# Group-normalised softmax attention with projection, NF4 dequantisation and a second layer

A Trainium2 kernel in raw Bass, and a series of changes to it. Each change is traced through the code, then its result is given.

`layer0` runs eight batches of group normalisation, eight-head softmax attention and a projection with residual, and dequantises NF4 weights alongside; `layer1` consumes its results. Each batch is a loop of 32 units, one pair of heads by one block of 128 keys, with the Q, K, V, projection and group-norm products filled into two spare PSUM banks as `FILL` lists them. Operands are split into HI and LO parts, and each `split_product` sums the three pairs in `SPLITS`. TensorE multiplies, ScalarE takes exponentials and HI parts, VectorE takes maxima, inverse sums and LO parts, GpSimd scales the values, and the sync engine issues the DMAs. Counted semaphores order the engines; raw weights are staged in `probs` and `x_ring` before the loop needs those buffers.

## The inputs

The reference program's inputs, by name, type and shape:

~~~text
x: float32 [8, 512, 32, 32]
L0_conv_gn_w: float32 [512]
L0_conv_gn_b: float32 [512]
L0_conv_w_qkv: float32 [1536, 512]
L0_conv_b_qkv: float32 [1536]
L0_conv_w_proj: float32 [512, 512]
L0_conv_b_proj: float32 [512]
L1_attn_W_qkv: float32 [1536, 512]
L1_attn_b_qkv: float32 [1536]
L1_attn_W_out: float32 [512, 512]
L1_attn_b_out: float32 [512]
L1_ffn_qidx: int32 [512, 512]
L1_ffn_scales: float32 [4096]
L1_ffn_W: float32 [512, 512]
~~~

## The kernel

This version passes the check below. Parts that the changes do not touch are left out, as marked.

~~~python
from contextlib import ExitStack
import concourse.bass as bass
import numpy as np
from concourse import mybir
F32 = mybir.dt.float32
F32R = mybir.dt.float32r
I32 = mybir.dt.int32
ALU = mybir.AluOpType
ACT = mybir.ActivationFunctionType
AX_X = mybir.AxisListType.X
P = 128
B, C, L = 8, 512, 1024
CH = C // P
HEADS = 8
HD = C // HEADS
PAIRS = HEADS // 2
HALF = 512
SC = L // P
UNITS = PAIRS * SC
NF4_W = C * C // B // P
GROUPS = 32
GN_EPS = 1e-5
LN_EPS = 1e-5
HI, LO = 0, 1
SPLITS = ((HI, HI), (HI, LO), (LO, HI))
# ... lines 26 to 29 left out
QK_ORDER = [("Q", 0, 0), ("K", 0, 0), ("Q", 0, 1), ("K", 0, 1), ("K", 1, 0), ("Q", 1, 0), ("Q", 1, 1), ("K", 1, 1),
            ("Q", 2, 0), ("K", 2, 0), ("Q", 2, 1), ("K", 2, 1), ("Q", 3, 0), ("K", 3, 0), ("Q", 3, 1), ("K", 3, 1)]
def QK(kind, pair, half, rel=0):
    return ("QK", rel, QK_ORDER.index((kind, pair, half)))
def V(s, rel=0):
    return ("V", rel, s)
def H(j):
    return ("H", -1, j)
WHOLE = (0, 1)
FILL = {
# ... lines 40 to 47 left out
    8 * 3: [(QK("K", 3, 1), WHOLE)],
    8 * 3 + 5: [(QK("Q", 0, 0, 1), WHOLE), (QK("K", 0, 0, 1), WHOLE)],
    8 * 3 + 6: [(QK("Q", 0, 1, 1), WHOLE), (V(0, 1), WHOLE)],
    8 * 3 + 7: [(V(1, 1), WHOLE), (V(2, 1), WHOLE)],
}
for _p in (1, 2):
    FILL[8 * _p] = [(QK("K", _p, 1), (0,))]
    FILL[8 * _p + 1] = [(QK("K", _p, 1), (1,))]
    FILL[8 * _p + 2] = [(QK("Q", _p + 1, 0), (0,))]
    FILL[8 * _p + 3] = [(QK("Q", _p + 1, 0), (1,))]
    FILL[8 * _p + 4] = [(QK("K", _p + 1, 0), WHOLE)]
    FILL[8 * _p + 5] = [(QK("Q", _p + 1, 1), (0,))]
    FILL[8 * _p + 6] = [(QK("Q", _p + 1, 1), (1,))]
G1, G2 = ("G", 1, 0), ("G", 1, 1)
FILL[8 * 2 + 3].append((G1, WHOLE))
FILL[8 * 2 + 6].append((G2, WHOLE))
TILES = [t for k in range(UNITS) for t, parts in FILL.get(k, []) if 1 in parts]
NEXT_QKV = [t for k in range(24, UNITS) for t, _ in FILL.get(k, []) if t[1] == 1]
def deferred(k):
    return k % SC < SC - 1 and len(FILL.get(k, [])) == 1 and 1 in FILL[k][0][1]
W_PROJ_SPLIT = 3
GN_STATS = {9: 0, 11: 1, 13: 2, 15: 3}
GN_AGGREGATE, GN_POWER, GN_AFFINE = 16, 22, 24
GN_SCALE = {24: (0, 1), 26: (2,), 27: (3,)}
GN_LO = {25: (0,), 26: (1,), 27: (2,), 28: (3,)}
def exists(tile, b):
    if not isinstance(b, int):
        return True
    return {-1: tile[1] == 1, 0: tile[1] != -1, B - 1: tile[1] != 1, B: tile[1] == -1}.get(b, True)
def bank_of(tile):
    return TILES.index(tile) % 2
def bank_user_before(tile, b):
    n = TILES.index(tile)
    for m in range(n - 2, n - 2 * len(TILES), -2):
        prev, prev_b = TILES[m % len(TILES)], b + m // len(TILES)
        if isinstance(prev_b, int) and prev_b < -1:
            return None
        if exists(prev, prev_b):
            return prev, prev_b + prev[1]
    return None
assert len(TILES) % 2 == 0
FFN0, FFN1, NEXT0, NEXT1 = range(4)
BESIDE_LAST_BATCH = {
# ... lines 91 to 97 left out
BESIDE_LAST_PROJECTION = {
# ... lines 99 to 105 left out
def layer0(nc, sem, x, w_qk_t, w_v_t, w_proj_t, b_v, vectors, group_mean, qidx, scales, t_dram, w_lora_dram):
    ctx = ExitStack()
    def sb(name, shape, dt=F32):
        return ctx.enter_context(nc.sbuf_tensor(name, shape, dt))
    with ctx:
        wv = sb("wv", [P, 2, CH, C], F32R)
        wqk = sb("wqk", [P, 2, CH, 2 * C], F32R)
        xn = sb("xn", [P, 2, CH, L], F32R)
        kk = sb("kk", [P, 2, 2, L], F32R)
        v_sb = sb("v_sb", [P, SC, C])
        probs = sb("probs", [P, 2, 2, L])
        qq = sb("qq", [P, 2, 2, L], F32R)
        wp = sb("wp", [P, 2, CH, C], F32R)
        a_sb = sb("a_sb", [P, 2, CH, L], F32R)
        x_ring = sb("x_ring", [P, 2, L])
# ... lines 121 to 127 left out
        BQ, BK, BP, GW, GB = range(5)
        bq_scaled = sb("bq_scaled", [P, CH])
        gmat = sb("gmat", [P, P])
        neg_half = sb("neg_half", [P, CH])
        neg_max = sb("neg_max", [P, 2, 2])
        row_sum = sb("row_sum", [P, 2, 2])
        inv_sum = sb("inv_sum", [P, 2, 2])
        st = sb("st", [P, CH, 2, 6])
        mv = sb("mv", [P, CH, 2])
        g_mean = sb("g_mean", [P, CH])
        dev = sb("dev", [P, CH])
        dev2 = sb("dev2", [P, CH])
        spread = sb("spread", [P, CH])
        var_eps = sb("var_eps", [P, CH])
        rstd = sb("rstd", [P, CH])
        g_scale = sb("g_scale", [P, CH])
        g_tmp = sb("g_tmp", [P, CH])
        g_shift = sb("g_shift", [P, CH])
        x0 = v_sb[:, :, :].rearrange("p (i h) n -> p i (h n)", i=CH)
        raw_qk = probs[:, :, :, :].rearrange("p a b l -> p (a b l)").rearrange("p (c n) -> p c n", c=CH)
        raw_v = x_ring[:, :, :].rearrange("p a (b n) -> p (a b) n", b=2)
        raw_p = raw_v
        s_ps = [ctx.enter_context(nc.psum_tensor(f"scores{h}", [P, L], F32)) for h in range(2)]
        pv_ps = ctx.enter_context(nc.psum_tensor("pv_ps", [P, L], F32))
        fill_ps = [ctx.enter_context(nc.psum_tensor(f"fill{i}", [P, HALF], F32)) for i in range(2)]
        const_loaded, bv_loaded, weights_split = sem("const_loaded"), sem("bv_loaded"), sem("weights_split")
        qk_loaded, wv_loaded, wp_loaded = sem("w_qk_loaded"), sem("w_v_loaded"), sem("w_proj_loaded")
        x0_loaded = [sem(f"x0_loaded{i}") for i in range(CH)]
        weights_hi = sem("weights_hi")
        const_made = sem("const_made")
        stats_loaded = [sem(f"stats_loaded{i}") for i in range(2)]
        norm_loaded = [sem(f"norm_loaded{i}") for i in range(2)]
        res_loaded = [sem(f"res_loaded{i}") for i in range(2)]
        late_loaded = [sem(f"late_res_loaded{i}") for i in range(CH)]
        stats_done, gn_aggregated, gn_chain = sem("stats_done"), sem("gn_aggregated"), sem("gn_chain")
        gn_power_in, gn_power_out, gn_affine = sem("gn_power_in"), sem("gn_power_out"), sem("gn_affine")
        x_scaled, xn_hi_done, xn_done = sem("x_scaled"), sem("xn_hi_done"), sem("xn_done")
        ready = {k: sem(f"{k}_tile_ready") for k in ("QK", "V", "H", "G")}
        evacuated = {k: sem(f"{k}_tile_evacuated") for k in ("QK", "V", "H", "G")}
        qk_hi_done = sem("qk_hi_done")
        k_copied = [sem(f"k_copied{h}") for h in range(2)]
        scores_ready = [sem(f"scores_ready{h}") for h in range(2)]
# ... lines 170 to 174 left out
        nf4_q_loaded, nf4_scale_loaded, nf4_done, nf4_stored = (sem("nf4_q_loaded"), sem("nf4_scale_loaded"), sem("nf4_done"),
                                                                sem("nf4_stored"))
        per_batch = {"QK": 16, "V": 8, "H": 8, "G": 2}
        def count(tile, b):
            return per_batch[tile[0]] * b + tile[2] + 1
        def wait(eng, s, value):
            if not isinstance(value, int) or value > 0:
                eng.wait_ge(s, value)
        def chunk(b, i):
            return x0[:, i, :] if isinstance(b, int) and b == 0 else x_ring[:, i % 2, :]
        def body_loop(eng, body):
            body(0)
            with eng.Fori(1, B - 1) as b:
                body(b)
            body(B - 1)
        def sync(sp, loads, late_res):
            def load_stats(b, i):
                if i >= 2:
                    sp.wait_ge(stats_done, CH * b + i - 1)
                elif isinstance(b, int) and b == 1:
                    sp.wait_ge(weights_split, 4)
                elif not isinstance(b, int) or b > 1:
                    sp.wait_ge(t_stored[i], 32 * (b - 1))
                sp.dma_start(x_ring[:, i % 2, :], x[b, i * P:(i + 1) * P, :]).then_inc(stats_loaded[i % 2], 16)
            def load_norm(b, i):
                if i >= 2:
                    sp.wait_ge(xn_done, CH * b + i - 1)
                else:
                    sp.wait_ge(stats_done, CH * b + i + 3)
                sp.dma_start(x_ring[:, i % 2, :], x[b, i * P:(i + 1) * P, :]).then_inc(norm_loaded[i % 2], 16)
            def load_residual(b, i):
                if i >= 2:
                    sp.wait_ge(t_stored[i % 2], 32 * b + 16)
                else:
                    sp.wait_ge(xn_done, CH * (b + 1) + i + 3)
                sp.dma_start(x_ring[:, i % 2, :], x[b, i * P:(i + 1) * P, :]).then_inc(res_loaded[i % 2], 16)
            def store_t(b, o):
                sp.wait_ge(evacuated["H"], 8 * b + 2 * o + 2)
                src = late_res[o] if isinstance(b, int) and b == B - 1 else x_ring[:, o % 2, :]
                sp.dma_start(t_dram[b, o * P:(o + 1) * P, :], src).then_inc(t_stored[o % 2], 16)
            def load_nf4_indices(b):
                if not isinstance(b, int) or b > 0:
                    sp.wait_ge(nf4_done, 32 * b - 2)
                sp.dma_start(nf4_q[:, :], qidx[b]).then_inc(nf4_q_loaded, 16)
            def load_nf4_scales(b):
                sp.dma_start(nf4_scale[:, :], scales[b]).then_inc(nf4_scale_loaded, 16)
            def store_nf4(b):
                sp.wait_ge(nf4_done, 32 * b + 32)
                sp.dma_start(w_lora_dram[b], nf4_w[:, :]).then_inc(nf4_stored, 16)
            def copy_k(b, pair, half):
                sp.wait_ge(evacuated["QK"], count(QK("K", pair, half), b))
                cols = slice(half * HALF, (half + 1) * HALF)
                sp.dma_start(kk[64:128, 0, :, cols].bitcast(F32), kk[0:64, 0, :, cols].bitcast(F32)).then_inc(k_copied[half], 16)
                sp.dma_start(kk[0:64, 1, :, cols].bitcast(F32), kk[64:128, 1, :, cols].bitcast(F32)).then_inc(k_copied[half], 16)
            sp.dma_start(gmat[:, :], group_mean).then_inc(const_loaded, 16)
            sp.dma_start(bias[:, :, :], vectors).then_inc(const_loaded, 16)
            for i in range(CH):
                sp.dma_start(x0[:, i, :], x[0, i * P:(i + 1) * P, :]).then_inc(x0_loaded[i], 16)
            sp.dma_start(raw_qk, w_qk_t.rearrange("(c p) n -> p c n", p=P)).then_inc(qk_loaded, 16)
            sp.dma_start(raw_v, w_v_t.rearrange("(c p) n -> p c n", p=P)).then_inc(wv_loaded, 16)
            sp.dma_start(bv_rows[:, :], b_v.partition_broadcast(P)).then_inc(bv_loaded, 16)
            sp.wait_ge(weights_split, 3)
            sp.dma_start(raw_p, w_proj_t.rearrange("(c p) n -> p c n", p=P)).then_inc(wp_loaded, 16)
            load_nf4_indices(0)
            load_nf4_scales(0)
            copy_k(0, 0, 0)
            def body(b):
                first, last = isinstance(b, int) and b == 0, isinstance(b, int) and b == B - 1
                copy_k(b, 0, 1)
                if not first:
                    load_residual(b - 1, 0)
                    load_residual(b - 1, 1)
                    store_t(b - 1, 0)
                copy_k(b, 1, 0)
                if not first:
                    load_residual(b - 1, 2)
                    store_t(b - 1, 1)
                    load_residual(b - 1, 3)
                    store_t(b - 1, 2)
                    store_t(b - 1, 3)
                if not last:
                    load_stats(b + 1, 0)
                    load_stats(b + 1, 1)
                copy_k(b, 1, 1)
                if not last:
                    load_stats(b + 1, 2)
                    load_stats(b + 1, 3)
                else:
                    sp.wait_ge(ready["V"], 8 * B)
                    loads("wv spent")
                copy_k(b, 2, 0)
                copy_k(b, 2, 1)
                if not last:
                    load_norm(b + 1, 0)
                    load_norm(b + 1, 1)
                copy_k(b, 3, 0)
                copy_k(b, 3, 1)
                if not last:
                    load_norm(b + 1, 2)
                    load_norm(b + 1, 3)
                    copy_k(b + 1, 0, 0)
                    load_nf4_indices(b + 1)
                    store_nf4(b)
                    load_nf4_scales(b + 1)
                else:
                    for i in range(2):
                        sp.wait_ge(t_stored[i], 32 * b)
                    loads("wqk, xn and x_ring spent")
                    for o in range(CH):
                        if o == 2:
                            sp.wait_ge(scores_ready[1], UNITS * b + 3 * SC)
                        sp.dma_start(late_res[o], x[b, o * P:(o + 1) * P, :]).then_inc(late_loaded[o], 16)
                    store_nf4(b)
# ... lines 288 to 293 left out
        def tensor(pe, step1):
            def split_product(out, stationary, moving, parts, before_last_chunk=None):
                steps = [(c, a, m) for c in range(CH) for a, m in SPLITS]
                cut = len(steps) // 2
                for part in parts:
                    for k in range(part * cut, (part + 1) * cut):
                        c, a, m = steps[k]
                        if k == len(steps) - len(SPLITS) and before_last_chunk:
                            before_last_chunk()
                        mm = pe.matmul(out, stationary(a, c), moving(m, c), start=(k == 0), stop=(k == len(steps) - 1))
                return mm
            def tile(t, b, parts):
                kind, rel, n = t
                if isinstance(b, int) and b == B:
                    out = s_ps[n // 2 % 2][:, n % 2 * HALF:(n % 2 + 1) * HALF]
                    if n >= 4:
                        pe.wait_ge(evacuated["H"], 8 * (B - 1) + n - 3)
                    elif n % 2 == 0:
                        pe.wait_ge(exp_done[n // 2], UNITS * B)
                else:
                    out = fill_ps[bank_of(t)]
                if 0 in parts:
                    before = bank_user_before(t, b) if not isinstance(b, int) or b < B else None
                    if before:
                        wait(pe, evacuated[before[0][0]], count(*before))
                    if kind in ("QK", "V") and rel == 1:
                        pe.wait_ge(xn_done, CH * (b + 2))
                    if kind == "H" and n == 0:
                        pe.wait_ge(a_done, 2 * (PAIRS * b - 1))
                if kind == "QK":
                    which, pair, half = QK_ORDER[n]
                    col = (pair if which == "Q" else PAIRS + pair) * P
                    mm = split_product(out[:, :], lambda a, c: wqk[:, a, c, col:col + P],
                                       lambda m, c: xn[:, m, c, half * HALF:(half + 1) * HALF], parts)
                elif kind == "V":
                    mm = split_product(out[:, :], lambda a, c: xn[:, a, c, n * P:(n + 1) * P],
                                       lambda m, c: wv[:, m, c, :], parts)
                elif kind == "H":
                    o, half = n // 2, n % 2
                    mm = split_product(out[:, :], lambda a, c: wp[:, a, c, o * P:(o + 1) * P],
                                       lambda m, c: a_sb[:, m, c, half * HALF:(half + 1) * HALF], parts,
                                       (lambda: pe.wait_ge(a_done, 2 * PAIRS * b)) if n == 0 else None)
                else:
                    pe.wait_ge(gn_aggregated, 2 * (b + 1) + n + 1)
                    mm = pe.matmul(out[:, 0:CH], gmat[:, :], mv[:, :, 0] if n == 0 else spread[:, :],
                                   start=True, stop=True)
                if 1 in parts:
                    mm.then_inc(ready[kind], 1)
            def scores(b, k, h):
# ... lines 343 to 349 left out
                for half in range(2):
                    for part in (HI, LO):
                        mm = pe.matmul(s_ps[h][:, half * HALF:(half + 1) * HALF],
                                       kk[:, h, part, s * P:(s + 1) * P],
                                       qq[:, pair % 2, h, half * HALF:(half + 1) * HALF],
                                       start=(part == HI), stop=(part == LO))
                mm.then_inc(scores_ready[h], 1)
            def values(b, k):
                s = k % SC
                pe.wait_ge(vs_ready, UNITS * b + k + 1)
                for half in range(2):
                    if s == 0:
                        wait(pe, a_done, 2 * (PAIRS * b + k // SC) - 1 + half)
                    for h in range(2):
                        mm = pe.matmul(pv_ps[64 * h:64 * h + 64, half * HALF:(half + 1) * HALF],
                                       vs[:, k % 2, h * HD:(h + 1) * HD],
                                       probs[:, k % 2, h, half * HALF:(half + 1) * HALF],
                                       start=(s == 0), stop=(s == SC - 1))
                mm.then_inc(pv_done, 1)
# ... lines 369 to 371 left out
            for t in NEXT_QKV:
                pe.wait_ge(weights_split, 3 if t[0] == "V" else 1 if QK_ORDER[t[2]][0] == "Q" else 2)
                tile(t, -1, WHOLE)
            def body(b):
                for k in range(UNITS):
                    fill = [(t, parts) for t, parts in FILL.get(k, []) if exists(t, b)]
                    scores(b, k, 0)
                    between = len(fill) == 1
                    for t, parts in fill[:between]:
                        tile(t, b, parts)
                    scores(b, k, 1)
                    if k > 0:
                        values(b, k - 1)
                    elif not isinstance(b, int) or b > 0:
                        values(b - 1, UNITS - 1)
                    for t, parts in fill[between:]:
                        tile(t, b, parts)
                    if isinstance(b, int) and b == B - 1:
                        for s in BESIDE_LAST_BATCH.get(k, ()):
                            step1(s, -1)
# ... lines 392 to 397 left out
        def scalar(act, step1):
            def evacuate(t, b):
                kind, rel, n = t
                bb = b + rel
                if kind != "QK":
                    return
                which, pair, half = QK_ORDER[n]
                act.wait_ge(ready["QK"], count(t, bb))
                cols = slice(half * HALF, (half + 1) * HALF)
                ps = fill_ps[bank_of(t)]
                if which == "K":
                    wait(act, scores_ready[1], UNITS * bb + SC * (pair - 1) + 4 * (half + 1))
                    dst = [kk[64 * h:64 * h + 64, h, HI, cols] for h in range(2)]
                    add = [bias[64 * h:64 * h + 64, BK, pair:pair + 1] for h in range(2)]
                else:
                    wait(act, scores_ready[1], UNITS * bb + SC * (pair - 1))
                    dst = [qq[64 * h:64 * h + 64, pair % 2, h, cols] for h in range(2)]
                    add = [bq_scaled[64 * h:64 * h + 64, pair:pair + 1] for h in range(2)]
                for h in range(2):
                    ins = nc.scalar.activation(dst[h], ps[64 * h:64 * h + 64, :], ACT.Identity, bias=add[h])
                ins.then_inc(qk_hi_done, 1)
            def exponentials(b, k):
                g = UNITS * b + k
                for h in range(2):
                    act.wait_ge(max_ready[h], g + 1)
                    wait(act, pv_done, g - 1 if not isinstance(g, int) or g > 1 else 0)
                    nc.scalar.activation(probs[:, k % 2, h, :], s_ps[h][:, :], ACT.Exp,
                                         bias=neg_max[:, k % 2, h:h + 1],
                                         accum_out=row_sum[:, k % 2, h:h + 1]).then_inc(exp_done[h], 1)
            def attention_hi(b, pair):
                act.wait_ge(pv_done, UNITS * b + SC * (pair + 1))
                wait(act, ready["H"], 8 * b)
                for half in range(2):
                    cols = slice(half * HALF, (half + 1) * HALF)
                    nc.scalar.activation(a_sb[:, HI, pair, cols], pv_ps[:, cols], ACT.Copy).then_inc(a_hi_done, 1)
            def normalised_hi(b, i):
                act.wait_ge(x_scaled, CH * b + i + 1)
                wait(act, ready["QK"], 16 * b)
                nc.scalar.activation(xn[:, HI, i, :], chunk(b, i), ACT.Copy).then_inc(xn_hi_done, 1)
            act.wait_ge(qk_loaded, 16)
            nc.scalar.activation(wqk[:, HI, :, 0:C], raw_qk[:, :, 0:C], ACT.Copy, scale=0.125).then_inc(weights_hi, 1)
            act.wait_ge(const_made, 2)
            normalised_hi(0, 0)
            normalised_hi(0, 1)
            nc.scalar.activation(wqk[:, HI, :, C:], raw_qk[:, :, C:], ACT.Copy).then_inc(weights_hi, 1)
            normalised_hi(0, 2)
            normalised_hi(0, 3)
            act.wait_ge(wv_loaded, 16)
            nc.scalar.activation(wv[:, HI, :, :], raw_v, ACT.Copy).then_inc(weights_hi, 1)
            for t in NEXT_QKV:
                evacuate(t, -1)
            def body(b):
                last = isinstance(b, int) and b == B - 1
                for k in range(UNITS):
                    exponentials(b, k)
                    if k == W_PROJ_SPLIT and isinstance(b, int) and b == 0:
                        act.wait_ge(wp_loaded, 16)
                        nc.scalar.activation(wp[:, HI, :, :], raw_p, ACT.Copy).then_inc(weights_hi, 1)
                    if k % SC == 0 and k > 0:
                        attention_hi(b, k // SC - 1)
                    elif k == 0 and (not isinstance(b, int) or b > 0):
                        attention_hi(b - 1, PAIRS - 1)
                    for t, parts in FILL.get(k, []):
                        if 1 in parts and exists(t, b):
                            evacuate(t, b)
                    if not last:
                        for i in GN_SCALE.get(k, ()):
                            normalised_hi(b + 1, i)
                    else:
                        for s in BESIDE_LAST_BATCH.get(k, ()):
                            step1(s, -1)
            body_loop(act, body)
            attention_hi(B - 1, PAIRS - 1)
            for j in range(8):
                for s in BESIDE_LAST_PROJECTION.get(j, ()):
                    step1(s, -1)
        def vector(dve, step1, late_res):
            def evacuate(t, b):
                kind, rel, n = t
                bb = b + rel
                late = isinstance(b, int) and b == B
                ps = s_ps[n // 2 % 2][:, n % 2 * HALF:(n % 2 + 1) * HALF] if late else fill_ps[bank_of(t)]
                if kind == "QK":
                    which, pair, half = QK_ORDER[n]
                    dve.wait_ge(qk_hi_done, count(t, bb))
                    cols = slice(half * HALF, (half + 1) * HALF)
                    for h in range(2):
                        rows, other = slice(64 * h, 64 * h + 64), slice(64 - 64 * h, 128 - 64 * h)
                        if which == "K":
                            hi, dst, add = kk[rows, h, HI, cols], kk[rows, h, LO, cols], bias[rows, BK, pair:pair + 1]
                        else:
                            hi, dst = qq[rows, pair % 2, h, cols], qq[other, pair % 2, h, cols]
                            add = bq_scaled[rows, pair:pair + 1]
                        ins = nc.vector.scalar_tensor_tensor(out=dst, in0=ps[rows, :], scalar=add, in1=hi.bitcast(F32),
                                                             op0=ALU.add, op1=ALU.subtract)
                    ins.then_inc(evacuated["QK"], 1)
                elif kind == "V":
                    dve.wait_ge(ready["V"], count(t, bb))
                    wait(dve, vs_ready, UNITS * bb - SC + n + 1 if not isinstance(bb, int) or bb > 0 else 0)
                    nc.vector.tensor_tensor(v_sb[:, n, :], ps[:, :], bv_rows[:, :], ALU.add)\
                        .then_inc(evacuated["V"], 1)
                elif kind == "H":
                    o, half = n // 2, n % 2
                    dve.wait_ge(ready["H"], count(t, bb))
                    if late:
                        dve.wait_ge(late_loaded[o], 16)
                    else:
                        dve.wait_ge(res_loaded[o % 2], 32 * bb + 16 * (o // 2 + 1))
                    slot = (late_res[o] if late else x_ring[:, o % 2, :])[:, half * HALF:(half + 1) * HALF]
                    nc.vector.scalar_tensor_tensor(out=slot, in0=ps[:, :], scalar=bias[:, BP, o:o + 1], in1=slot,
                                                   op0=ALU.add, op1=ALU.add).then_inc(evacuated["H"], 1)
                elif n == 0:
                    group_spread(bb)
                else:
                    dve.wait_ge(ready["G"], count(t, bb))
                    nc.vector.tensor_scalar(var_eps[:, :], ps[:, 0:CH], GN_EPS, None, ALU.add)\
                        .then_inc(evacuated["G"], 1)
# ... lines 515 to 528 left out
            def group_spread(b):
                dve.wait_ge(ready["G"], count(G1, b))
                nc.vector.tensor_copy(g_mean[:, :], fill_ps[bank_of(G1)][:, 0:CH]).then_inc(evacuated["G"], 1)
                dve.wait_ge(evacuated["G"], count(G1, b))
                nc.vector.tensor_tensor(dev[:, :], mv[:, :, 0], g_mean[:, :], ALU.subtract).then_inc(gn_chain, 1)
                dve.wait_ge(gn_chain, 2 * b + 1)
                nc.vector.tensor_tensor(dev2[:, :], dev[:, :], dev[:, :], ALU.mult).then_inc(gn_chain, 1)
                dve.wait_ge(gn_chain, 2 * b + 2)
                nc.vector.tensor_tensor(spread[:, :], dev2[:, :], mv[:, :, 1], ALU.add).then_inc(gn_aggregated, 1)
            def affine(b):
# ... lines 539 to 542 left out
                dve.wait_ge(gn_affine, 3 * b + 2)
                nc.vector.tensor_tensor(g_shift[:, :], bias[:, GB, :], g_tmp[:, :], ALU.subtract).then_inc(gn_affine, 1)
            def scale_x(b, i):
                if not isinstance(b, int) or b > 0:
                    dve.wait_ge(norm_loaded[i % 2], 32 * (b - 1) + 16 * (i // 2 + 1))
                if i == 0:
                    dve.wait_ge(gn_affine, 3 * (b + 1))
                slot = chunk(b, i)
                nc.vector.tensor_scalar(slot, slot, g_scale[:, i:i + 1], g_shift[:, i:i + 1], ALU.mult, ALU.add)\
                    .then_inc(x_scaled, 1)
            def normalised_lo(b, i):
                dve.wait_ge(xn_hi_done, CH * b + i + 1)
                nc.vector.tensor_tensor(xn[:, LO, i, :], chunk(b, i), xn[:, HI, i, :].bitcast(F32),
                                        ALU.subtract).then_inc(xn_done, 1)
            def attention_lo(b, pair):
                for half in range(2):
                    dve.wait_ge(a_hi_done, 2 * (PAIRS * b + pair) + half + 1)
                    cols = slice(half * HALF, (half + 1) * HALF)
                    nc.vector.tensor_tensor(a_sb[:, LO, pair, cols], pv_ps[:, cols], a_sb[:, HI, pair, cols].bitcast(F32),
                                            ALU.subtract).then_inc(a_done, 1)
            def maxima(b, k):
                for h in range(2):
# ... lines 565 to 567 left out
            def inverse_sums(b, k):
                g = UNITS * b + k
                for h in range(2):
                    dve.wait_ge(exp_done[h], g + 1)
                wait(dve, vs_ready, g - 1 if not isinstance(g, int) or g > 1 else 0)
                nc.vector.reciprocal(inv_sum[:, k % 2, :], row_sum[:, k % 2, :]).then_inc(inv_ready, 1)
            nc.vector.memset(neg_half[:, :], -0.5).then_inc(const_made, 1)
            dve.wait_ge(const_loaded, 16 * 2)
            nc.vector.tensor_scalar(bq_scaled[:, :], bias[:, BQ, :], 0.125, None, ALU.mult).then_inc(const_made, 1)
            for i in range(CH):
                statistics(0, i)
            aggregate(0)
            evacuate(G1, -1)
            evacuate(G2, -1)
            affine(0)
            scale_x(0, 0)
            scale_x(0, 1)
            scale_x(0, 2)
            scale_x(0, 3)
            dve.wait_ge(weights_hi, 1)
            nc.vector.scalar_tensor_tensor(out=wqk[:, LO, :, 0:C], in0=raw_qk[:, :, 0:C], scalar=0.125,
                                           in1=wqk[:, HI, :, 0:C].bitcast(F32), op0=ALU.mult, op1=ALU.subtract)\
                .then_inc(weights_split, 1)
            for i in range(CH):
                normalised_lo(0, i)
            dve.wait_ge(weights_hi, 2)
            nc.vector.tensor_tensor(wqk[:, LO, :, C:], raw_qk[:, :, C:], wqk[:, HI, :, C:].bitcast(F32), ALU.subtract)\
                .then_inc(weights_split, 1)
            dve.wait_ge(weights_hi, 3)
            nc.vector.tensor_tensor(wv[:, LO, :, :], raw_v, wv[:, HI, :, :].bitcast(F32), ALU.subtract)\
                .then_inc(weights_split, 1)
            dve.wait_ge(bv_loaded, 16)
            for t in NEXT_QKV:
                evacuate(t, -1)
            def body(b):
                last = isinstance(b, int) and b == B - 1
                for k in range(UNITS):
                    maxima(b, k)
                    if k % SC and deferred(k - 1):
                        evacuate(FILL[k - 1][0][0], b)
                    if not last and k in GN_STATS:
                        statistics(b + 1, GN_STATS[k])
                    if not last:
                        if k == GN_AFFINE:
                            affine(b + 1)
                        for i in GN_LO.get(k, ()):
                            normalised_lo(b + 1, i)
                        for i in GN_SCALE.get(k, ()):
                            scale_x(b + 1, i)
                    inverse_sums(b, k)
                    if k == W_PROJ_SPLIT + 1 and isinstance(b, int) and b == 0:
                        dve.wait_ge(weights_hi, 4)
                        nc.vector.tensor_tensor(wp[:, LO, :, :], raw_p, wp[:, HI, :, :].bitcast(F32), ALU.subtract)\
                            .then_inc(weights_split, 1)
                    if k % SC == 0 and k > 0:
                        attention_lo(b, k // SC - 1)
                    elif k == 0 and (not isinstance(b, int) or b > 0):
                        attention_lo(b - 1, PAIRS - 1)
                    for t, parts in FILL.get(k, []):
                        if 1 in parts and exists(t, b) and not deferred(k):
                            evacuate(t, b)
                    if not last:
                        if k == GN_AGGREGATE:
                            aggregate(b + 1)
                    else:
                        for s in BESIDE_LAST_BATCH.get(k, ()):
                            step1(s, -1)
            body_loop(dve, body)
            attention_lo(B - 1, PAIRS - 1)
            for j in range(8):
                evacuate(H(j), B)
                for s in BESIDE_LAST_PROJECTION.get(j, ()):
                    step1(s, -1)
        def gpsimd(pool, step1):
# ... lines 642 to 659 left out
            def body(b):
                last = isinstance(b, int) and b == B - 1
                for k in range(UNITS):
                    g = UNITS * b + k
                    pair, s = k // SC, k % SC
                    pool.wait_ge(inv_ready, g + 1)
                    if pair == 0:
                        pool.wait_ge(evacuated["V"], 8 * b + s + 1)
                    wait(pool, pv_done, g - 1 if not isinstance(g, int) or g > 1 else 0)
                    if k == 1:
                        pool.wait_ge(nf4_q_loaded, 16 * b + 16)
                        wait(pool, nf4_stored, 16 * b)
                    elif k > 1:
                        pool.wait_ge(nf4_done, 32 * b + k)
                    if k == UNITS - 1:
                        pool.wait_ge(nf4_scale_loaded, 16 * b + 16)
                    nc.gpsimd.tensor_tensor(
                        vs[:, k % 2, :].rearrange("p (h d) -> p h d", h=2),
                        v_sb[:, s, pair * P:(pair + 1) * P].rearrange("p (h d) -> p h d", h=2),
                        inv_sum[:, k % 2, :].unsqueeze(2).to_broadcast([P, 2, HD]), ALU.mult).then_inc(vs_ready, 1)
                    if k == GN_POWER and not last:
                        power(b + 1)
                    dequantise(b, k)
                    if last:
                        for step in BESIDE_LAST_BATCH.get(k, ()):
                            step1(step, -1)
# ... lines 686 to 693 left out
STEPS = (
# ... lines 695 to 705 left out
SHARED = ("K", "V", "Y", "WF", "G", "OB", "A", "O")
TILES1 = [s for s in STEPS if s[0] in SHARED]
LATER = {"MEAN", "VAR", "CAST", "SPLIT"}
# ... lines 709 to 728 left out
def layer1(nc, sem, spent, t_dram, w_kv_t, w_q, w_out_t, w_ffn_t, w_lora_dram, b_v, vectors, consts, out):
    ctx = ExitStack()
    def sb(name, shape, dt=F32):
        return ctx.enter_context(nc.sbuf_tensor(name, shape, dt))
    with ctx:
# ... lines 734 to 745 left out
        MEAN_OF, ONES, IDENT = range(3)
        bias = part("bias1", [P, 3, CH])
        BQ, BK, BO = range(3)
# ... lines 749 to 769 left out
        late_res = [w[:, 2 * i:2 * i + 2, :].rearrange("p a n -> p (a n)") for w in (wo, wq) for i in range(2)]
        matrix = {"A": {HI: a_hi, LO: a_lo}, "WF": {HI: wf[:, HI, :, :], LO: wf[:, LO, :, :]}}
        tile_ps = [ctx.enter_context(nc.psum_tensor(f"tile{i}", [P, HALF], F32)) for i in range(3)]
        kt_ps = [ctx.enter_context(nc.psum_tensor(f"kt_ps{i}", [P, HALF], F32)) for i in range(2)]
        ctx_ps = ctx.enter_context(nc.psum_tensor("ctx_ps", [P, PAIRS, P], F32))
        cast_ps = ctx.enter_context(nc.psum_tensor("cast_ps", [P, HALF], F32))
        var_ps = ctx.enter_context(nc.psum_tensor("var_ps", [P, HALF], F32))
# ... lines 777 to 799 left out
        def count(step, b):
            return per[step[0]] * (b - 1 if step[0] == "Y" else b) + number(step) + 1
        def job_index(b, job):
            return 4 * b + job - {-1: -2, B: 2}.get(b, 0) if isinstance(b, int) else 4 * b + job
        def norm_of(b, job):
            return (2, b - 1, job) if job in (FFN0, FFN1) else (1, b + 1, job - 2)
        def halves(t, half):
            return t[:, :, half * HALF:(half + 1) * HALF]
        def wait(eng, s, value):
            if not isinstance(value, int) or value > 0:
                eng.wait_ge(s, value)
# ... lines 811 to 820 left out
        def sync(sp):
# ... lines 822 to 843 left out
            def loads(what):
                if what == "wv spent":
                    sp.dma_start(ke[:, :, :], w_kv_t.rearrange("(c p) n -> p c n", p=P)).then_inc(kv_loaded, 16)
                else:
# ... lines 848 to 968 left out
        def scalar(act):
            def step(s, b):
                kind = s[0]
                ps = tile_ps[TILES1.index(s) % 3] if kind in SHARED else None
                if kind == "KV":
                    if s[1] == 0:
                        act.wait_ge(kv_loaded, 16)
                        act.wait_ge(*spent["QK"])
                    nc.scalar.activation(wkv[:, HI, s[1], :], ke[:, s[1], :], ACT.Copy).then_inc(kv_hi, 1)
                elif kind == "K":
                    d, half = s[1], s[2]
# ... lines 980 to 988 left out
                elif kind == "T":
                    act.wait_ge(ready["T"], count(s, b))
                    wait(act, ready["X"], 8 * b + s[1] - 1)
                    nc.scalar.activation(kt_sb[:, s[1] % 2, :], kt_ps[s[1] % 2][:, :], ACT.Copy).then_inc(evacuated["T"], 1)
                elif kind == "G":
                    act.wait_ge(ready["G"], count(s, b))
                    act.wait_ge(k_inv_ready, b + 1)
                    nc.scalar.activation(g_sb[:, s[1], :], ps[:, :], ACT.Copy, scale=k_inv[:, s[1]:s[1] + 1])\
                        .then_inc(evacuated["G"], 1)
                elif kind in ("A", "WF"):
                    act.wait_ge(ready[kind], count(s, b))
                    if kind == "A":
                        wait(act, ready["O"], 8 * b)
                    nc.scalar.activation(matrix[kind][HI][:, s[1], :], ps[:, :], ACT.Copy).then_inc(matrix_hi_done[kind], 1)
                elif kind == "MEAN":
                    j = job_index(b, s[1])
# ... lines 1005 to 1008 left out
                elif kind == "SPLIT":
                    n, bb, half = norm_of(b, s[1])
                    act.wait_ge(normalised, job_index(b, s[1]) + 1)
                    if n == 1:
                        if isinstance(bb, int) and bb == 0 and half == 0:
                            act.wait_ge(*spent["scores"])
                        wait(act, ready["O"], 8 * (bb - 1) + 4 * (half + 1) if not isinstance(bb, int) or bb > 0 else 0)
                        dst = halves(tn1[:, HI, :, :], half)
                    else:
                        if half == 1:
                            act.wait_ge(ready["Y"], 8 * bb + 4)
                        dst = tn2[:, HI, :, :]
                    nc.scalar.activation(dst, halves(xc, half), ACT.Copy).then_inc(hi_done[n], 1)
            def rest():
                iterations(act, step)
            return step, rest
        def vector(dve):
            def step(s, b):
# ... lines 1027 to 1031 left out
                elif kind == "KV":
                    dve.wait_ge(kv_hi, s[1] + 1)
                    nc.vector.tensor_tensor(wkv[:, LO, s[1], :], ke[:, s[1], :], wkv[:, HI, s[1], :].bitcast(F32),
                                            ALU.subtract).then_inc(kv_split, 1)
                elif kind == "E":
                    d = s[1]
# ... lines 1038 to 1056 left out
                elif kind in ("A", "WF"):
                    dve.wait_ge(matrix_hi_done[kind], count(s, b))
                    hi, lo = matrix[kind][HI], matrix[kind][LO]
                    nc.vector.tensor_tensor(lo[:, s[1], :], ps[:, :], hi[:, s[1], :].bitcast(F32), ALU.subtract)\
                        .then_inc(evacuated[kind], 1)
                elif kind == "O":
# ... lines 1063 to 1076 left out
                elif kind == "MEAN":
# ... lines 1078 to 1081 left out
                    nc.vector.tensor_tensor(halves(xc, half), src, cast_ps[:, :].unsqueeze(1).to_broadcast([P, CH, HALF]),
                                            ALU.subtract).then_inc(centred, 1)
                elif kind == "VAR":
                    j = job_index(b, s[1])
# ... lines 1086 to 1098 left out
                elif kind == "SPLIT":
# ... lines 1100 to 1103 left out
                    if n == 1:
                        hi, dst = halves(tn1[:, HI, :, :], half), halves(tn1[:, LO, :, :], half)
                    else:
                        hi, dst = tn2[:, HI, :, :], tn2[:, LO, :, :]
                    nc.vector.tensor_tensor(dst, halves(xc, half), hi.bitcast(F32), ALU.subtract).then_inc(lo_done[n], 1)
            def rest():
                dve.wait_ge(*spent["nf4"])
# ... lines 1111 to 1150 left out
def program(nc, x, w_qk_t, w_v_t, w_proj_t, b_v0, vectors0, group_mean,
            w_kv_t, w_q, w_out_t, w_ffn_t, qidx, scales, b_v1, vectors1, consts, t_dram, w_lora_dram, out):
    with ExitStack() as ctx:
        def sem(name):
            return ctx.enter_context(nc.semaphore(name))
# ... lines 1156 to 1183 left out
def kernel(**inputs):
    import concourse.bacc as bacc
    from concourse.bass_utils import run_bass_kernel_spmd
    def columns(*vs):
        return np.ascontiguousarray(np.stack([v.reshape(CH, P).T for v in vs], axis=1))
# ... lines 1189 to 1216 left out
    args = [nc.dram_tensor(k, v.shape, mybir.dt.from_np(v.dtype), kind="ExternalInput").ap() for k, v in arrays.items()]
    args.append(nc.dram_tensor("t_between", (B, C, L), F32).ap())
    args.append(nc.dram_tensor("w_lora", (B, P, NF4_W), F32).ap())
    args.append(nc.dram_tensor("out_0", (B, C, L), F32, kind="ExternalOutput").ap())
# ... lines 1221 to 1224 left out
~~~

## The check

Each version is built for the chip and then run in the instruction-level simulator with its race detector on. The run must end, and the outputs must be finite and agree with the reference within bounds. A version can fail by a data race (a PSUM bank conflict among them), a semaphore race, a deadlock, NaN or inf, wrong values, a read of memory that it has not written, or a refusal by the build. The simulator fills memory that was never written with NaN and refuses most reads of bytes that still belong to an earlier tile.

## Change 1, to the kernel above

~~~diff
--- before.py
+++ after.py
@@ -65,7 +65,6 @@
 NEXT_QKV = [t for k in range(24, UNITS) for t, _ in FILL.get(k, []) if t[1] == 1]
 def deferred(k):
     return k % SC < SC - 1 and len(FILL.get(k, [])) == 1 and 1 in FILL[k][0][1]
-W_PROJ_SPLIT = 3
 GN_STATS = {9: 0, 11: 1, 13: 2, 15: 3}
 GN_AGGREGATE, GN_POWER, GN_AFFINE = 16, 22, 24
 GN_SCALE = {24: (0, 1), 26: (2,), 27: (3,)}
@@ -146,7 +145,7 @@
         x0 = v_sb[:, :, :].rearrange("p (i h) n -> p i (h n)", i=CH)
         raw_qk = probs[:, :, :, :].rearrange("p a b l -> p (a b l)").rearrange("p (c n) -> p c n", c=CH)
         raw_v = x_ring[:, :, :].rearrange("p a (b n) -> p (a b) n", b=2)
-        raw_p = raw_v
+        raw_p = probs[:, 0, :, :].rearrange("p a (b n) -> p (a b) n", b=2)
         s_ps = [ctx.enter_context(nc.psum_tensor(f"scores{h}", [P, L], F32)) for h in range(2)]
         pv_ps = ctx.enter_context(nc.psum_tensor("pv_ps", [P, L], F32))
         fill_ps = [ctx.enter_context(nc.psum_tensor(f"fill{i}", [P, HALF], F32)) for i in range(2)]
@@ -192,7 +191,7 @@
                 if i >= 2:
                     sp.wait_ge(stats_done, CH * b + i - 1)
                 elif isinstance(b, int) and b == 1:
-                    sp.wait_ge(weights_split, 4)
+                    sp.wait_ge(weights_split, 3)
                 elif not isinstance(b, int) or b > 1:
                     sp.wait_ge(t_stored[i], 32 * (b - 1))
                 sp.dma_start(x_ring[:, i % 2, :], x[b, i * P:(i + 1) * P, :]).then_inc(stats_loaded[i % 2], 16)
@@ -233,7 +232,7 @@
             sp.dma_start(raw_qk, w_qk_t.rearrange("(c p) n -> p c n", p=P)).then_inc(qk_loaded, 16)
             sp.dma_start(raw_v, w_v_t.rearrange("(c p) n -> p c n", p=P)).then_inc(wv_loaded, 16)
             sp.dma_start(bv_rows[:, :], b_v.partition_broadcast(P)).then_inc(bv_loaded, 16)
-            sp.wait_ge(weights_split, 3)
+            sp.wait_ge(weights_split, 2)
             sp.dma_start(raw_p, w_proj_t.rearrange("(c p) n -> p c n", p=P)).then_inc(wp_loaded, 16)
             load_nf4_indices(0)
             load_nf4_scales(0)
@@ -444,15 +443,14 @@
             normalised_hi(0, 3)
             act.wait_ge(wv_loaded, 16)
             nc.scalar.activation(wv[:, HI, :, :], raw_v, ACT.Copy).then_inc(weights_hi, 1)
+            act.wait_ge(wp_loaded, 16)
+            nc.scalar.activation(wp[:, HI, :, :], raw_p, ACT.Copy).then_inc(weights_hi, 1)
             for t in NEXT_QKV:
                 evacuate(t, -1)
             def body(b):
                 last = isinstance(b, int) and b == B - 1
                 for k in range(UNITS):
                     exponentials(b, k)
-                    if k == W_PROJ_SPLIT and isinstance(b, int) and b == 0:
-                        act.wait_ge(wp_loaded, 16)
-                        nc.scalar.activation(wp[:, HI, :, :], raw_p, ACT.Copy).then_inc(weights_hi, 1)
                     if k % SC == 0 and k > 0:
                         attention_hi(b, k // SC - 1)
                     elif k == 0 and (not isinstance(b, int) or b > 0):
@@ -593,9 +591,10 @@
             dve.wait_ge(weights_hi, 2)
             nc.vector.tensor_tensor(wqk[:, LO, :, C:], raw_qk[:, :, C:], wqk[:, HI, :, C:].bitcast(F32), ALU.subtract)\
                 .then_inc(weights_split, 1)
-            dve.wait_ge(weights_hi, 3)
-            nc.vector.tensor_tensor(wv[:, LO, :, :], raw_v, wv[:, HI, :, :].bitcast(F32), ALU.subtract)\
-                .then_inc(weights_split, 1)
+            for n, w, raw in ((3, wv, raw_v), (4, wp, raw_p)):
+                dve.wait_ge(weights_hi, n)
+                nc.vector.tensor_tensor(w[:, LO, :, :], raw, w[:, HI, :, :].bitcast(F32), ALU.subtract)\
+                    .then_inc(weights_split, 1)
             dve.wait_ge(bv_loaded, 16)
             for t in NEXT_QKV:
                 evacuate(t, -1)
@@ -615,10 +614,6 @@
                         for i in GN_SCALE.get(k, ()):
                             scale_x(b + 1, i)
                     inverse_sums(b, k)
-                    if k == W_PROJ_SPLIT + 1 and isinstance(b, int) and b == 0:
-                        dve.wait_ge(weights_hi, 4)
-                        nc.vector.tensor_tensor(wp[:, LO, :, :], raw_p, wp[:, HI, :, :].bitcast(F32), ALU.subtract)\
-                            .then_inc(weights_split, 1)
                     if k % SC == 0 and k > 0:
                         attention_lo(b, k // SC - 1)
                     elif k == 0 and (not isinstance(b, int) or b > 0):
~~~

The change stages `w_proj_t` in `probs[:, 0]` instead of `x_ring`, moves the split of `wp` ahead of the batch loop, and lowers two `weights_split` waits in `sync` by one. Two things are to be checked: whether every read of `raw_qk` has finished before the DMA into `raw_p` starts, and whether both reads of `raw_p` have finished before `exponentials(0, 0)` writes `probs[:, 0]`.

`raw_qk` covers all of `probs` and has four readers. ScalarE's two copies into `wqk[:, HI]` bring `weights_hi` to 1 and 2; VectorE's two subtractions wait for 1 and 2 and bring `weights_split` to 1 and 2. `sp.wait_ge(weights_split, 2)` thus releases the DMA after all four. Those counts need no ScalarE instruction behind its wait on `wp_loaded`, so that wait ends. `raw_v` stays in `x_ring`; its last reader makes the 3 that `load_stats(1, 0)` awaits.

`raw_p` is read by ScalarE's copy, which makes `weights_hi` 4, and by VectorE's split, which waits for 4. VectorE then evacuates `QK("Q", 0, 0, 1)`, making `evacuated["QK"]` 1; the Trainium skill's PSUM page calls its queue strict FIFO, so the split reads first. On TensorE `QK("Q", 0, 1, 1)` stands two places later in `TILES`, shares the bank, and waits for that 1 through `bank_user_before`. ScalarE waits for its `ready["QK"]` of 3 before `exponentials(0, 0)`. Both reads precede the write.

Verdict: it passes the check.

Result: the version passed the check.

## Change 2, on top of change 1

~~~diff
--- before.py
+++ after.py
@@ -191,7 +191,7 @@
                 if i >= 2:
                     sp.wait_ge(stats_done, CH * b + i - 1)
                 elif isinstance(b, int) and b == 1:
-                    sp.wait_ge(weights_split, 3)
+                    sp.wait_ge(weights_split, 4)
                 elif not isinstance(b, int) or b > 1:
                     sp.wait_ge(t_stored[i], 32 * (b - 1))
                 sp.dma_start(x_ring[:, i % 2, :], x[b, i * P:(i + 1) * P, :]).then_inc(stats_loaded[i % 2], 16)
@@ -232,7 +232,7 @@
             sp.dma_start(raw_qk, w_qk_t.rearrange("(c p) n -> p c n", p=P)).then_inc(qk_loaded, 16)
             sp.dma_start(raw_v, w_v_t.rearrange("(c p) n -> p c n", p=P)).then_inc(wv_loaded, 16)
             sp.dma_start(bv_rows[:, :], b_v.partition_broadcast(P)).then_inc(bv_loaded, 16)
-            sp.wait_ge(weights_split, 2)
+            sp.wait_ge(weights_split, 3)
             sp.dma_start(raw_p, w_proj_t.rearrange("(c p) n -> p c n", p=P)).then_inc(wp_loaded, 16)
             load_nf4_indices(0)
             load_nf4_scales(0)
@@ -315,8 +315,13 @@
                     before = bank_user_before(t, b) if not isinstance(b, int) or b < B else None
                     if before:
                         wait(pe, evacuated[before[0][0]], count(*before))
-                    if kind in ("QK", "V") and rel == 1:
-                        pe.wait_ge(xn_done, CH * (b + 2))
+                if kind in ("QK", "V") and rel == 1:
+                    for part in parts:
+                        if part == 0:
+                            pe.wait_ge(xn_done, CH * (b + 2) - (CH // 2 if parts == (0,) else 0))
+                        elif parts == (1,):
+                            pe.wait_ge(xn_done, CH * (b + 2))
+                if 0 in parts:
                     if kind == "H" and n == 0:
                         pe.wait_ge(a_done, 2 * (PAIRS * b - 1))
                 if kind == "QK":
~~~

The change raises two `weights_split` waits in `sync` by one and makes the `xn_done` wait in `tile` depend on which parts of the product are issued. Two things are to be checked: whether `scalar` and `vector` can reach the raised counts without needing a DMA held behind them, and whether each part of `split_product` reads only `xn` chunks that its `xn_done` count covers.

In the version it starts from, ScalarE copies `raw_v` into `wv[:, HI]`, making `weights_hi` 3, before `act.wait_ge(wp_loaded, 16)`. That copy needs `wv_loaded`, whose DMA `sync` issues ahead of its wait. VectorE's split of `wv` waits for `weights_hi` 3 and makes `weights_split` 3, which releases the DMA into `raw_p`. Then `wp_loaded` reaches 16, the copy of `wp` makes `weights_hi` 4, and the split makes `weights_split` 4, all before the batch loop. `load_stats(1, 0)` therefore gets its 4. Both waits are only stricter, so they still cover `raw_qk` and `raw_v`.

`split_product` has 12 steps, three per chunk, cut at 6: part 0 reads `xn` chunks 0 and 1, part 1 reads 2 and 3. `normalised_lo` adds one to `xn_done` per chunk, in order, after waiting for that chunk's HI part. For `parts` of `(0,)` the wait is `CH * (b + 2) - 2`, which is chunks 0 and 1 of batch `b + 1`. For `(1,)` and `WHOLE` it is `CH * (b + 2)`, all four. Every chunk read is covered.

Verdict: it passes the check.

Result: the version passed the check.

## Change 3, on top of change 1

~~~diff
--- before.py
+++ after.py
@@ -591,10 +591,9 @@
             dve.wait_ge(weights_hi, 2)
             nc.vector.tensor_tensor(wqk[:, LO, :, C:], raw_qk[:, :, C:], wqk[:, HI, :, C:].bitcast(F32), ALU.subtract)\
                 .then_inc(weights_split, 1)
-            for n, w, raw in ((3, wv, raw_v), (4, wp, raw_p)):
-                dve.wait_ge(weights_hi, n)
-                nc.vector.tensor_tensor(w[:, LO, :, :], raw, w[:, HI, :, :].bitcast(F32), ALU.subtract)\
-                    .then_inc(weights_split, 1)
+            dve.wait_ge(weights_hi, 3)
+            nc.vector.tensor_tensor(wv[:, LO, :, :], raw_v, wv[:, HI, :, :].bitcast(F32), ALU.subtract)\
+                .then_inc(weights_split, 1)
             dve.wait_ge(bv_loaded, 16)
             for t in NEXT_QKV:
                 evacuate(t, -1)
~~~

The change replaces the loop over `wv` and `wp` in `vector` with the split of `wv` alone. Two things are to be checked: whether every remaining wait on `weights_split` can be met by the increments that remain, and whether every part of `wp` that the "H" products in `tile` read has been written before they run.

Three increments of `weights_split` remain: the Q half of `wqk`, its K half, and `wv`. In the version it starts from, `sync` waits for 2 before the DMA into `raw_p` and for 3 in `load_stats(1, 0)`, and `tensor` waits for 1, 2 or 3 before the tiles of `NEXT_QKV`. No count above 3 is asked for there, so these waits are met. ScalarE's copy still writes `wp[:, HI]` and raises `weights_hi` to 4.

The removed loop's pass with `n` of 4 was the write of `wp[:, LO]`. An "H" tile calls `split_product` with the stationary operand `wp[:, a, c, o * P:(o + 1) * P]`, and `SPLITS` gives `a` the values HI, HI, LO for each chunk. `exists` keeps "H" out of batch 0, so the first such tile is issued in batch 1, for batch 0. Its steps 0 and 1 read the HI part, which ScalarE wrote. Step 2 reads `wp[:, LO, 0, ...]`, which still holds the fill of unwritten memory. The matmul reads memory that the kernel has not written.

Verdict: it reads memory that it has not written, or goes out of bounds.

Result: the version read memory that it had not written, or went out of bounds.

~~~text
RuntimeError: Attempt to read data for sbuf tensor wp (id: 13) accessed memory that's uninitialized
~~~
